# Conditioned linear layer with gated low-rank update, using seven-product block multiplication

A Trainium2 kernel in raw Bass, and a series of changes to it. Each change is traced through the code, then its result is given.

The kernel cuts the first half of the base weights into eight units; for each unit the tensor engine transposes four quads into PSUM banks, the scalar and vector engines split three of them into upper and lower fp16 parts, and four sums T1 to T4 are formed, whose lower parts Pool subtracts. Each of 32 steps then lifts conditioned blocks (cond, copy_a, s_upper, s_lower) and runs seven products for each of two halves, which copy_p and finish combine into four tiles per half. Units 4 to 7 are interleaved with the products of step 0, so PSUM banks such as BX[1], BD, BZ and BY[0] serve both quads and other work. The sync queue loads rows and tiles and stores results. Every engine runs its own in-order stream, and only counting semaphores such as w_tr, w_first, w_lo, p_copied and t_done order one engine against another.

## The inputs

The reference program's inputs, by name, type and shape:

~~~text
x: float32 [32, 128, 2048]
itok_B_0_30: int32 [32]
L0_cond_weights: float32 [32, 128, 128]
L0_ffn_W_base: float32 [2048, 2048]
L0_ffn_b_base: float32 [2048]
L0_ffn_W_gate: float32 [8, 2048]
L0_ffn_A: float32 [8, 16, 2048]
L0_ffn_B: float32 [8, 2048, 16]
~~~

## The kernel

This version passes the check below. Parts that the changes do not touch are left out, as marked.

~~~python
from contextlib import ExitStack
import concourse.bass as bass
from concourse import mybir
P = 128
NB = 32
T = 2048
O = 2048
NP = NB // 2
KH = T // 2
C4 = 4
Q = C4 * P
NSTEP = 2 * NP
E, R = 8, 16
ER = E * R
HW = ER + E
NU = 8
SCALING = 16.0 / R
TOP = 2.0 ** 14
TOP_X = 2.0 ** 13
TOP_W = 2.0 ** 12
TOP_A = 2.0 ** 13
EXP_MASK = 0x7F800000
TINY = 2.0 ** -60
Y_DOWN = 2.0 ** -22
Y_UNIT = 2.0 ** -4
ALU = mybir.AluOpType
ACT = mybir.ActivationFunctionType
# ... lines 28 to 32 left out
AX_X = mybir.AxisListType.X
NPROD = 7
# ... lines 35 to 37 left out
SLOTS = 9
WHOLE = 3
NXR = 6
def adaln_ffn_kernel(nc, x, idx, w_cond, w_base, b_base, w_gate, a_lora, b_lora, out):
    part_dram = nc.dram_tensor("part_scratch", [NB, P, O], F32, kind="Internal").ap()
    h_dram = nc.dram_tensor("h_scratch", [NP, P, 2 * HW], F32, kind="Internal").ap()
    ft_dram = nc.dram_tensor("ft_scratch", [P, 3 * 2 * C4 * HW], F16, kind="Internal").ap()
    bt_dram = nc.dram_tensor("bt_scratch", [P, 2 * O], F16, kind="Internal").ap()
    wt_dram = nc.dram_tensor("wt_scratch", [NPROD, 2, P, 2, C4, Q], F16, kind="Internal").ap()
    inv_dram = nc.dram_tensor("inv_scratch", [P, O], BF16, kind="Internal").ap()
    with ExitStack() as ctx:
        def sb(name, shape, dt=F32):
            return ctx.enter_context(nc.sbuf_tensor(name, shape, dt))
        def bank(name):
            return ctx.enter_context(nc.psum_tensor(name, [P, Q], F32))
        def sem(name):
            return ctx.enter_context(nc.semaphore(name))
        TT = sb("TT", [P, NPROD, 2, 2, C4, Q], F16)
        FT = sb("FT", [P, 3, 2, C4 * HW], F16)
        BT = sb("BT", [P, 2, O], F16)
        bias = BT[:, :, :].rearrange("p s o -> p (s o)").bitcast(F32)
        inv_w = sb("inv_w", [P, O], BF16)
        X = sb("x", [P, 2, KH])
        XP = sb("x_parts", [P, 2, 2, KH], F16)
        WC = sb("w_cond", [P, 2, P])
        WCP = sb("w_cond_parts", [P, 2, 2, P], F16)
        AF = sb("a_full", [P, 4, Q])
        SO = sb("s_parts", [P, SLOTS, 2, C4, P], F16)
        XR = sb("x_res", [P, NXR, Q])
        PC = sb("p_copies", [P, 3, Q])
        TM = sb("t_sums", [P, 2, Q])
# ... lines 69 to 74 left out
        NPIECE = 3
# ... lines 76 to 118 left out
        hw_max = sb("hw_max", [P, 2, 1])
        hw_clamped = sb("hw_clamped", [P, 2, 1])
        hw_pow2 = sb("hw_pow2", [P, 2, 1])
        hw_rpow2 = sb("hw_rpow2", [P, 2, 1])
        hw_inv = sb("hw_inv", [P, 2])
        BX = [bank("bank_x0"), bank("bank_x1")]
        BY = [bank("bank_y0"), bank("bank_y1")]
        BZ = bank("bank_z")
        BD = bank("bank_d")
        BC = bank("bank_c")
        BH = bank("bank_h")
        def bank_of(g, i):
            if g == NU // 2:
                return (BX[1], BD)[i % 2]
            if g > NU // 2:
                return (BX[1], BD, BZ, BY[0])[i]
            return (BX[0], BX[1], BY[0], BY[1])[i]
        xr_rows = XR[:, :, :].rearrange("p (s t) n -> p s (t n)", t=2)
        xp_rows = XP[:, :, :, :].rearrange("p a b n -> p (a b n)").bitcast(F32).rearrange("p (s n) -> p s n", s=2)
        af_rows = AF[:, :, :].rearrange("p (s t) n -> p s (t n)", t=2)
        early_rows = [xr_rows[:, 1, :], xr_rows[:, 2, :], bias[:, 0:KH], bias[:, KH:2 * KH]]
        def rows_of(g, i):
            if g < NU // 2:
                return early_rows[(2 * g + i) % 4]
            return (X, af_rows, xp_rows, af_rows)[g - NU // 2][:, i, :]
        slot_rows = SO[:, :, :, :, :].rearrange("p s a c n -> p s (a c n)").bitcast(F32)
        def c12_of(g):
            return slot_rows[:, 7, :] if g >= NU // 2 else PC[:, 0, :]
        def t_full(g, q):
            if g >= NU // 2:
                return {T1: slot_rows[:, 8, :], T3: late_words[:, 784:1296], T2: XR[:, 4, :], T4: XR[:, 5, :]}[q]
            return {T1: PC[:, 1, :], T3: PC[:, 2, :], T2: TM[:, 0, :], T4: TM[:, 1, :]}[q]
        WINDOWS = []
        for g in range(NU):
            WINDOWS += [(g, (0, 1, 2, 3))] if g == WHOLE else [(g, (0, 1)), (g, (2, 3))]
        SAVED = (B11, B22, B21, T1, T3, T2, T4)
        full = [AF[:, 2 * i:2 * i + 2, :].rearrange("p a n -> p (a n)") for i in range(2)]
        def window_of(n):
            return WINDOWS[n - 1] if 0 < n <= len(WINDOWS) else (None, ())
        def window_ahead(n):
            return WINDOWS[n] if n < len(WINDOWS) else (None, ())
        def halves(row, chunks):
            return row.rearrange("p (a n) -> p a n", a=2)[:, :, chunks[0] * P:(chunks[-1] + 1) * P]
# ... lines 162 to 170 left out
        F_WORDS = 2 * C4 * HW
# ... lines 172 to 273 left out
        NJ = O // P
# ... lines 275 to 285 left out
        P1_COPY, P5_COPY, U2_COPY, P4_COPY = range(4)
        def n_copy(n, s, i):
            return 4 * (2 * n + s) + i + 1
        C11, C12, C21, C22 = range(4)
        def n_tile(n, s, c):
            return 4 * (2 * n + s) + c + 1
        def n_s(n, q):
            return NPROD * n + q + 1
# ... lines 294 to 310 left out
        def _(sp):
            def load_x(n):
                p, k = pair(n)
                sp.dma_start(X[:, :, :], x[2 * p:2 * p + 2, :, k * KH:(k + 1) * KH].rearrange("b p t -> p b t")
                             ).then_inc(x_in, 16)
                for i in range(2):
                    b = 2 * p + i
                    row = sp.value_load(idx_sb[0:1, b:b + 1], min_val=0, max_val=w_cond.shape[0] - 1)
                    sp.dma_start(WC[:, i, :], w_cond[bass.ds(row, 1)].rearrange("a c d -> c (a d)")
                                 ).then_inc(wc_in, 16)
            def load_rows(g):
                k, u = g // NU, g % NU
                s, r = u // 4, u % 4
                for i in range(2):
                    o = s * KH + i * Q + r * P
                    at = (2 * g + i) % 4 + 4 * (g // (NU // 2))
                    sp.dma_start(rows_of(g, i), w_base[o:o + P, k * KH:(k + 1) * KH]).then_inc(stage_in[at], 16)
# ... lines 328 to 349 left out
            def load_tile(m):
                n, j = m // 8, m % 8
                p, k = pair(n)
                i, o = tile_of(j)
                src = x if k == 0 else part_dram
                sp.dma_start(XR[:, xr_slot(m), :], src[2 * p + i, :, o:o + Q]).then_inc(xr_in[xr_slot(m)], 16)
            def store_tile(m):
                n, j = m // 8, m % 8
                p, k = pair(n)
                i, o = tile_of(j)
                if k == 1 and j < 4:
                    sp.wait_ge(d_added, 8 * (n - NP) + j + 1)
                else:
                    sp.wait_ge(r_added, m + 1)
                dst = part_dram if k == 0 else out
                sp.dma_start(dst[2 * p + i, :, o:o + Q], XR[:, xr_slot(m), :]).then_inc(xr_out[xr_slot(m)], 16)
# ... lines 366 to 382 left out
            for m in range(2, 4):
                load_tile(m)
            sp.wait_ge(s_lo, NPROD)
            load_rows(5)
            sp.wait_ge(b_lo, 1)
            sp.dma_start(bt_dram, BT_first).then_inc(bt_out, 16)
            sp.wait_ge(f_lo, 2)
            sp.dma_start(ft_dram, FT_second.rearrange("p f s n -> p (f s n)")).then_inc(ft_out, 16)
            sp.wait_ge(w_tr, 4 * 5)
            load_x(1)
            sp.wait_ge(ft_out, 16)
            load_rows(6)
            store_tile(0)
            sp.wait_ge(w_tr, 4 * 6)
            load_rows(7)
            for m in range(1, 4):
                store_tile(m)
            sp.wait_ge(w_sum_lo, 4 * NU)
            load_tile(4)
            load_tile(5)
            sp.wait_ge(h_ready, 1)
            sp.dma_start(h_dram[0], h[:, :, :].rearrange("p b n -> p (b n)")).then_inc(h_out, 16)
            for m in range(3):
                sp.wait_ge(xr_out[xr_slot(m)], xr_turn(m))
                load_tile(m + NXR)
            sp.wait_ge(xp_lo, 4)
            load_x(2)
            for n in range(NSTEP):
                p, k = pair(n)
                g, chunks = window_of(n)
                if n == NP - 1:
                    sp.wait_ge(h_done, NP)
                    sp.wait_ge(ft_out, 16)
# ... lines 416 to 464 left out
        def _(pool):
# ... lines 466 to 476 left out
            pool.wait_ge(consts, E + 2)
            def w_lower(g):
                u = g % NU
                for i, q in enumerate((T1, T3, T2, T4)):
                    pool.wait_ge(w_sum_hi, 4 * g + i + 1)
                    nc.gpsimd.tensor_tensor(t_dst(q, u, 1), quads(t_full(g, q)), t_dst(q, u, 0),
                                            ALU.subtract).then_inc(w_sum_lo, 1)
            def add_bias(m):
                _, o = tile_of(m % 8)
                pool.wait_ge(xr_in[xr_slot(m)], xr_turn(m))
                link(nc.gpsimd.tensor_tensor(XR[:, xr_slot(m), :], XR[:, xr_slot(m), :], bias[:, o:o + Q], ALU.add))
# ... lines 488 to 494 left out
            def split_f_lo(k, dst):
                pool.wait_ge(f_hi, k + 1)
                nc.gpsimd.tensor_tensor(dst[:, 0:2, 1, :].rearrange("p f (c n) -> p f c n", n=HW),
                                        F12[k].rearrange("p (f c) n -> p f c n", f=2),
                                        dst[:, 0:2, 0, :].rearrange("p f (c n) -> p f c n", n=HW), ALU.subtract)
                nc.gpsimd.tensor_tensor(dst[:, 2, 1, :].rearrange("p (c n) -> p c n", n=HW), F21[k],
                                        dst[:, 2, 0, :].rearrange("p (c n) -> p c n", n=HW),
                                        ALU.subtract).then_inc(f_lo, 1)
            def add_r(m):
                n, j = m // 8, m % 8
                if n >= NP:
                    if j >= 4:
                        pool.wait_ge(d_added, 8 * (n - NP) + j + 1)
                    else:
                        pool.wait_ge(xr_in[xr_slot(m)], xr_turn(m))
                pool.wait_ge(r_ready, m + 1)
                nc.gpsimd.tensor_tensor(XR[:, xr_slot(m), :], XR[:, xr_slot(m), :], TM[:, m % 2, :],
                                        ALU.add).then_inc(r_added, 1)
# ... lines 513 to 516 left out
                    b_staged.rearrange("p (e j r) -> p e j r", e=E, j=NJ)[:, :, k * (NJ // 4):(k + 1) * (NJ // 4), :])
            part.then_inc(b_reordered, 1)
            for g in range(4):
                w_lower(g)
            pool.wait_ge(a_copied, 4)
            pool.wait_ge(f_full, 2)
            for k in range(2):
                ins = nc.gpsimd.tensor_tensor(F21[k], F12[k][:, C4:2 * C4, :], F12[k][:, 0:C4, :], ALU.subtract)
            ins.then_inc(f_sum, 1)
            split_f_lo(0, FT[:, :, :, :])
            split_f_lo(1, FT_second)
            pool.wait_ge(bias_in, 16)
            add_bias(0)
            add_bias(1)
            w_lower(4)
            add_r(0)
            add_bias(2)
            w_lower(5)
            add_r(1)
            add_bias(3)
            w_lower(6)
            add_r(2)
            add_r(3)
            w_lower(7)
            for n in range(NSTEP):
                if n < NP:
                    begin = 4 if n == 0 else 0
                    g, chunks = window_of(n)
                    for c in chunks[1:3]:
                        add_up(g, c)
                    add_bias(8 * n + begin)
                    for j in range(begin, 8):
                        if j < 7:
                            add_bias(8 * n + j + 1)
                        add_r(8 * n + j)
                        if j == 0 and len(chunks) > 2:
                            add_up(g, chunks[3])
                else:
                    for j in range(8):
                        add_r(8 * n + j)
        @block.scalar
        def _(act):
            def split_x_hi(n, i):
                if i == 0:
                    act.wait_ge(x_scaled, n + 1)
                    g, chunks = window_of(n - 1)
                    if chunks:
                        act.wait_ge(bg_tr, n_chunk(g, chunks[-1]))
                    if n == 1:
                        act.wait_ge(w_tr, 4 * 7)
                else:
                    act.wait_ge(xs_added, n + 1)
                nc.scalar.activation(XP[:, 0, i, :], X[:, i, :], ACT.Copy, scale=xw_scale[:, i:i + 1])
                nc.scalar.activation(WCP[:, 0, i, :], WC[:, i, :], ACT.Copy,
                                     scale=xw_scale[:, 2 + i:3 + i]).then_inc(xp_hi, 1)
            def copy_a(n, u):
                act.wait_ge(cond_done, 4 * n + u + 1)
                if n > 0 and u == 0:
                    act.wait_ge(s_lo, NPROD * n)
                if n == 1 and u == 0:
                    act.wait_ge(w_tr, 4 * NU)
                g, chunks = window_of(n - 1)
                if chunks and u in (0, 2):
                    act.wait_ge(bg_lo, n_chunk(g, chunks[-2 + u // 2]))
                nc.scalar.activation(AF[:, u, :], BC[:, :], ACT.Copy, scale=Y_DOWN).then_inc(af_copied, 1)
            af_of = {A11: 0, S1: 1, A12: 2, S2: 0, A22: 3, S4: 2, S3: 1}
            def s_upper(n, q):
                m = NPROD * n + q
                if n == 1 and q == S1:
                    act.wait_ge(w_sum_lo, 4 * (NU - 1) + 1)
                if m >= SLOTS:
                    before = m - SLOTS
                    act.wait_ge(prod_done, n_prod(before // NPROD, 1, before % NPROD))
                if q == S2:
                    act.wait_ge(s_sums, 3 * n + 1)
# ... lines 592 to 595 left out
                else:
                    act.wait_ge(af_copied, 4 * n + (U_A11, U_S1, U_A12, None, U_A22)[q] + 1)
                nc.scalar.activation(SO[:, slot(n, q), 0, :, :], quads(AF[:, af_of[q], :]), ACT.Copy).then_inc(s_hi, 1)
            def copy_p(n, s, i):
                par = n % 2
                src, q, at, row = ((BX[s], 0, 0, 0), (BY[1], 1, 1, 1), (BX[s], 3, 0, 0), (BZ, 4, 2, 1))[i]
                act.wait_ge(prod_done, n_prod(n, s, q))
                before = 2 * n + s - 1
                if i == P1_COPY and before >= 0:
                    act.wait_ge(t_done, n_tile(before // 2, before % 2, C12))
                elif i == U2_COPY:
                    act.wait_ge(t_done, n_tile(n, s, C11))
                elif i == P5_COPY and before >= 0:
                    act.wait_ge(t_done, n_tile(before // 2, before % 2, C22))
                elif i == P4_COPY and before >= 0:
                    act.wait_ge(t_done, n_tile(before // 2, before % 2, C21))
                nc.scalar.activation(PC[:, at, :], src[:, :], ACT.Copy,
                                     scale=y_inv[:, par, row:row + 1]).then_inc(p_copied, 1)
            def sum_rows(g):
                k, u = g // NU, g % NU
                for i in range(2):
                    at = (2 * g + i) % 4 + 4 * (g // (NU // 2))
                    act.wait_ge(stage_in[at], 16 * (g % (NU // 2) // 2 + 1))
                    junk_at = ((B22, B11) if g >= NU // 2 else (B11, T1))[i]
                    ins = nc.scalar.activation(TT[:, junk_at, u // 4, :, :, u % 4 * P:(u % 4 + 1) * P],
                                               rows_of(g, i).rearrange("p (a c n) -> p a c n", a=2, c=C4), ACT.Abs,
                                               accum_out=row_sum[:, g % 2, i:i + 1])
                ins.then_inc(w_sums, 1)
            def w_upper_first(g):
                k, u = g // NU, g % NU
                s, r = u // 4, u % 4
                act.wait_ge(w_spread, g + 1)
                nc.scalar.copy(inv_w[:, s * KH:(s + 1) * KH].rearrange("p (i n) -> p i n", i=2)[:, :, r * P:(r + 1) * P],
                               BH[:, 0:2 * P].rearrange("p (i n) -> p i n", i=2)).then_inc(w_inv, 1)
                act.wait_ge(w_tr, 4 * g + 1)
                if g > 0:
                    act.wait_ge(w_sum, 4 * g - 2)
                nc.scalar.activation(c12_of(g), bank_of(g, 0)[:, :], ACT.Copy).then_inc(w_first, 1)
                upper(g, 1, B11)
            def upper(g, i, q):
                act.wait_ge(w_tr, 4 * g + i + 1)
                nc.scalar.activation(t_dst(q, g % NU, 0), quads(bank_of(g, i)[:, :]), ACT.Copy).then_inc(w_first, 1)
            def w_upper_rest(g):
                upper(g, 2, B22)
                upper(g, 3, B21)
                for i, q in enumerate((T1, T3, T2, T4)):
                    act.wait_ge(w_sum, 4 * g + i + 1)
                    if g == NU // 2:
                        if q in (T1, T3):
                            act.wait_ge(f_lo, i + 1)
                        elif q == T2:
                            act.wait_ge(b_lo, 1)
                        else:
                            act.wait_ge(bt_out, 16)
                    nc.scalar.activation(t_dst(q, g % NU, 0), quads(t_full(g, q)), ACT.Copy).then_inc(w_sum_hi, 1)
            def w_upper(g):
                w_upper_first(g)
                w_upper_rest(g)
            def sum_rows_ahead(g):
                if g == 0:
                    act.wait_ge(w_sum_lo, 4 * NU)
                if g > 0:
                    for part in range(2):
# ... lines 659 to 672 left out
            def copy_inv_ahead(g):
                act.wait_ge(bg_spread, g + 1)
                if g > 0:
                    act.wait_ge(bg_inv_out, 16 * g)
                nc.scalar.copy(inv_piece, BD[:, 0:2 * P]).then_inc(bg_inv, 1)
            def copy_chunk(g, c):
                act.wait_ge(bg_tr, n_chunk(g, c))
                if g == WHOLE and c >= 2:
                    act.wait_ge(bg_lo, n_chunk(g, c - 2))
                else:
                    act.wait_ge(s_lo, NPROD * (n_window(g, c) + 1))
                nc.scalar.activation(full[c % 2][:, 0:Q], BD[:, :], ACT.Copy).then_inc(bg_copied, 1)
            def upper_chunk(g, c):
                first_chunks = [(unit, chunks[0]) for unit, chunks in WINDOWS]
# ... lines 687 to 693 left out
                nc.scalar.activation(pieces[:, at, :, :], full[c % 2][:, P:8 * P].rearrange("p (q n) -> p q n", q=NPROD),
                                     ACT.Copy).then_inc(bg_hi, 1)
            def load_weights(s, q):
                act.wait_ge(prod_done, n_prod(NP - 1, s, q))
# ... lines 698 to 703 left out
            def lift_s(n, u, q):
                copy_a(n, u)
                s_upper(n, q)
            def split_f_hi(k, dst):
                nc.scalar.activation(dst[:, 0:2, 0, :].rearrange("p f (c n) -> p f c n", n=HW),
                                     F12[k].rearrange("p (f c) n -> p f c n", f=2), ACT.Copy)
                nc.scalar.activation(dst[:, 2, 0, :].rearrange("p (c n) -> p c n", n=HW), F21[k],
                                     ACT.Copy).then_inc(f_hi, 1)
            def copy_features(j):
                act.wait_ge(a_tr, j + 1)
                nc.scalar.activation(F12[j // 2][:, j % 2 * C4:(j % 2 + 1) * C4, 0:ER], quads(BZ[:, :]),
                                     ACT.Copy).then_inc(a_copied, 1)
            sum_rows(0)
            sum_rows(1)
# ... lines 718 to 746 left out
            for k in range(2):
                nc.scalar.activation(F12[k][:, :, ER:HW],
                                     BC[:, k * 8 * E:(k + 1) * 8 * E].rearrange("p (c n) -> p c n", c=8),
                                     ACT.Copy).then_inc(f_full, 1)
            act.wait_ge(agb_spread, 2)
            nc.scalar.copy(inv_b[:, :], BD[:, 0:ER]).then_inc(agb_inv, 1)
            s_upper(0, S4)
            s_upper(0, S3)
            nc.scalar.activation(BT_first[:, 0:O], b_transposed, ACT.Copy, scale=b_scale[:, 0:1]).then_inc(b_hi, 1)
            act.wait_ge(f_sum, 1)
            act.wait_ge(cond_done, 4)
            split_f_hi(0, FT[:, :, :, :])
            copy_p(0, 0, P1_COPY)
            split_f_hi(1, FT_second)
            w_upper_first(4)
            copy_p(0, 0, P5_COPY)
            sum_rows(5)
            w_upper_rest(4)
            copy_p(0, 0, U2_COPY)
            copy_p(0, 0, P4_COPY)
            w_upper_first(5)
            sum_rows(6)
            w_upper_rest(5)
            sum_rows(7)
            w_upper(6)
            w_upper_first(7)
            split_x_hi(1, 0)
            split_x_hi(1, 1)
            w_upper_rest(7)
            copy_p(0, 1, P1_COPY)
            copy_p(0, 1, P5_COPY)
            lift_s(1, U_A11, A11)
            lift_s(1, U_S1, S1)
            copy_p(0, 1, U2_COPY)
            lift_s(1, U_A12, A12)
            s_upper(1, S2)
            lift_s(1, U_A22, A22)
            sum_rows_ahead(0)
            copy_p(0, 1, P4_COPY)
            scale_rows_ahead(*window_ahead(0))
            s_upper(1, S4)
            s_upper(1, S3)
            for n in range(1, NSTEP):
# ... lines 790 to 820 left out
                if n >= NP:
                    act.wait_ge(hwT_filled, n - NP + 1)
                    nc.scalar.activation(hwT[:, 0, :], BD[:, 0:2 * P], ACT.Copy).then_inc(hwT_hi, 1)
                if whole:
                    copy_chunk(g, chunks[3])
# ... lines 826 to 877 left out
        def _(dve):
# ... lines 879 to 886 left out
            def find_maxima(n):
                if n > 0:
                    dve.wait_ge(amax_tr, n)
                dve.wait_ge(x_in, 16 * (n + 1))
                nc.vector.tensor_reduce(amax[:, 0:2], X[:, :, :], AX_X, ALU.max, apply_absolute_value=True)
                dve.wait_ge(wc_in, 32 * (n + 1))
                nc.vector.tensor_reduce(amax[:, 2:4], WC[:, :, :], AX_X, ALU.max,
                                        apply_absolute_value=True).then_inc(amax_ready, 1)
            def find_top(n):
                dve.wait_ge(amax_tr, n + 1)
                link(nc.vector.tensor_reduce(amax_top[:, :], BC[0:4, 0:P], AX_X, ALU.max))
                power_of_two(top_pow2[:, :], amax_top[:, :], top_clamped[:, :])
                if n > 0:
                    dve.wait_ge(amax_spread, n)
                nc.vector.tensor_scalar(top_diag[:, :], ident[0:4, 0:4], top_pow2[:, :], None,
                                        ALU.mult).then_inc(amax_top_ready, 1)
# ... lines 903 to 910 left out
            def split_x_lo(n, i):
                dve.wait_ge(xp_hi, 2 * n + i + 1)
                nc.vector.scalar_tensor_tensor(out=XP[:, 1, i, :], in0=X[:, i, :], scalar=xw_scale[:, i:i + 1],
                                               in1=XP[:, 0, i, :], op0=ALU.mult, op1=ALU.subtract)
                nc.vector.scalar_tensor_tensor(out=WCP[:, 1, i, :], in0=WC[:, i, :], scalar=xw_scale[:, 2 + i:3 + i],
                                               in1=WCP[:, 0, i, :], op0=ALU.mult, op1=ALU.subtract).then_inc(xp_lo, 1)
            af_of = {A11: 0, S1: 1, A12: 2, S2: 0, A22: 3, S4: 2, S3: 1}
            def s_lower(n, q):
                dve.wait_ge(s_hi, n_s(n, q))
                nc.vector.tensor_tensor(SO[:, slot(n, q), 1, :, :], quads(AF[:, af_of[q], :]), SO[:, slot(n, q), 0, :, :],
                                        ALU.subtract).then_inc(s_lo, 1)
# ... lines 922 to 924 left out
            def sum_s4_s3(n):
# ... lines 926 to 929 left out
                nc.vector.tensor_tensor(AF[:, 1, :], AF[:, 3, :], AF[:, 0, :], ALU.subtract).then_inc(s_sums, 1)
            def finish(n, s, c):
                m = 8 * n + 4 * s + c
                src, at, q, copy, op = ((BY[0], 0, 2, P1_COPY, ALU.add), (BY[1], 0, 5, U2_COPY, ALU.add),
                                        (BX[s], 2, 6, P4_COPY, ALU.subtract), (BX[s], 1, 6, P5_COPY, ALU.add))[c]
                _, o = tile_of(m % 8)
                dve.wait_ge(prod_done, n_prod(n, s, q))
                if n == NP and c == C11:
                    dve.wait_ge(inv_in[s], 16)
                dve.wait_ge(p_copied, n_copy(n, s, copy))
                if m >= 2:
                    dve.wait_ge(r_added, m - 1)
                nc.vector.scalar_tensor_tensor(out=TM[:, m % 2, :], in0=src[:, :],
                                               scalar=y_inv[:, n % 2, c // 2:c // 2 + 1],
                                               in1=PC[:, at, :], op0=ALU.mult, op1=op).then_inc(t_done, 1)
                dve.wait_ge(t_done, m + 1)
                nc.vector.tensor_tensor(TM[:, m % 2, :], TM[:, m % 2, :], inv_w[:, o:o + Q],
                                        ALU.mult).then_inc(r_ready, 1)
# ... lines 948 to 1027 left out
            def w_scales(g):
                dve.wait_ge(w_sums, g + 1)
                power_of_two(row_pow2[:, :], row_sum[:, g % 2, :], row_clamped[:, :])
                link(nc.vector.reciprocal(row_rpow2[:, :], row_pow2[:, :]))
                if g > 1:
                    dve.wait_ge(w_tr, 4 * (g - 1))
                if g > 0:
                    dve.wait_ge(w_spread, g)
                for i in range(2):
                    nc.vector.tensor_scalar(diag[g % 2][:, i, :], ident[:, :], row_rpow2[:, i:i + 1], TOP_W,
                                            ALU.mult, ALU.mult)
                    ins = nc.vector.tensor_scalar(diag_inv[:, i, :], ident[:, :], row_pow2[:, i:i + 1], 1.0 / TOP_W,
                                                  ALU.mult, ALU.mult)
                ins.then_inc(w_diag, 1)
            def lower(g, q, src):
                nc.vector.scalar_tensor_tensor(out=t_dst(q, g, 1), in0=quads(src[:, :]), scalar=1.0,
                                               in1=t_dst(q, g, 0), op0=ALU.mult, op1=ALU.subtract).then_inc(w_lo, 1)
            def w_sums_and_lower(g):
                w_first_sum(g)
                w_other_sums(g)
            def w_first_sum(g):
                q11 = bank_of(g, 1)
                dve.wait_ge(w_first, 4 * g + 2)
                if g > 0:
                    dve.wait_ge(w_sum_lo, 4 * g - 3)
                nc.vector.tensor_tensor(t_full(g, T1), c12_of(g), q11[:, :], ALU.subtract).then_inc(w_sum, 1)
                lower(g, B11, q11)
            def w_other_sums(g):
                q22, q21 = [bank_of(g, i) for i in (2, 3)]
                dve.wait_ge(w_first, 4 * g + 3)
                if g > 0:
                    dve.wait_ge(w_sum_lo, 4 * g - 2)
                nc.vector.tensor_tensor(t_full(g, T3), q22[:, :], c12_of(g), ALU.subtract).then_inc(w_sum, 1)
                if g > 0:
                    dve.wait_ge(w_sum_lo, 4 * g - 1)
                dve.wait_ge(w_sum, 4 * g + 1)
                nc.vector.tensor_tensor(t_full(g, T2), q22[:, :], t_full(g, T1), ALU.subtract).then_inc(w_sum, 1)
                lower(g, B22, q22)
                dve.wait_ge(w_first, 4 * g + 4)
                if g > 0:
                    dve.wait_ge(w_sum_lo, 4 * g)
                dve.wait_ge(w_sum, 4 * g + 3)
                nc.vector.tensor_tensor(t_full(g, T4), t_full(g, T2), q21[:, :], ALU.subtract).then_inc(w_sum, 1)
                lower(g, B21, q21)
# ... lines 1072 to 1105 left out
            def copy_b(j):
                dve.wait_ge(b_tr, j + 1)
                nc.vector.tensor_copy(
                    b_transposed.rearrange("q (k p j) -> q j k p", k=4, j=NJ)[:, C4 * j:C4 * (j + 1), :, :],
                    quads(BD[:, :]).rearrange("q c (k p) -> q c k p", k=4)).then_inc(b_copied, 1)
            w_scales(0)
            find_maxima(0)
# ... lines 1113 to 1140 left out
            agb_scales(2)
            nc.vector.tensor_scalar(b_scale[:, :], agb_rpow2[:, :], TOP, None, ALU.mult)
            nc.vector.tensor_scalar(agb_diag_inv[:, 0:P], ident[:, :], agb_pow2[:, :], 1.0 / TOP,
                                    ALU.mult, ALU.mult).then_inc(agb_diag, 1)
            s_lower(0, A12)
            s_lower(0, S2)
            sum_s4_s3(0)
            s_lower(0, A22)
            s_lower(0, S4)
            s_lower(0, S3)
            w_scales(4)
            dve.wait_ge(b_hi, 1)
            nc.vector.scalar_tensor_tensor(out=BT_first[:, O:2 * O], in0=b_transposed, scalar=b_scale[:, :],
                                           in1=BT_first[:, 0:O], op0=ALU.mult, op1=ALU.subtract).then_inc(b_lo, 1)
            w_first_sum(4)
            w_scales(5)
            w_other_sums(4)
            dve.wait_ge(w_sum_lo, 4 * (NU // 2))
            finish(0, 0, C11)
            w_first_sum(5)
            find_maxima(1)
            w_scales(6)
            w_other_sums(5)
            finish(0, 0, C12)
            w_first_sum(6)
            w_scales(7)
            w_other_sums(6)
            find_top(1)
            finish(0, 0, C21)
            finish(0, 0, C22)
            w_first_sum(7)
            scale_x(1)
            w_other_sums(7)
            split_x_lo(1, 0)
            split_x_lo(1, 1)
            features(0)
            finish(0, 1, C11)
            s_lower(1, A11)
            s_lower(1, S1)
            sum_s2(1)
            s_lower(1, A12)
            s_lower(1, S2)
            sum_s4_s3(1)
            s_lower(1, A22)
            finish(0, 1, C12)
            scales_ahead(0)
            s_lower(1, S4)
            s_lower(1, S3)
            find_maxima(2)
            finish(0, 1, C21)
            finish(0, 1, C22)
            for n in range(1, NSTEP):
                more, second = n + 1 < NSTEP, n >= NP
# ... lines 1194 to 1265 left out
                if second:
                    add_delta(n, 6)
                    add_delta(n, 7)
                finish(n, 1, C21)
                finish(n, 1, C22)
        @block.tensor
        def _(pe):
            def three(dst, lhs, rhs, start, stop, chained=False):
                nc.tensor.matmul(dst, lhs[0], rhs[0], start=start, stop=False, skip_group_check=chained)
                nc.tensor.matmul(dst, lhs[0], rhs[1], start=False, stop=False, skip_group_check=chained)
                return nc.tensor.matmul(dst, lhs[1], rhs[0], start=False, stop=stop, skip_group_check=chained)
            def spread(g):
                pe.wait_ge(w_diag, g + 1)
                if g > 0:
                    pe.wait_ge(w_inv, g)
                for i in range(2):
                    mm = nc.tensor.matmul(BH[:, i * P:(i + 1) * P], ones[:, :], diag_inv[:, i, :], start=True, stop=True)
                mm.then_inc(w_spread, 1)
            def w_quad(g, i):
                def consumed(unit, what):
                    if what == 0:
                        pe.wait_ge(w_first, 4 * unit + 1)
                    else:
                        pe.wait_ge(w_lo, 3 * unit + what)
                late_unit = NU // 2
                if 0 < g < late_unit or g > late_unit + 1:
                    consumed(g - 1, i)
                elif g == late_unit and i == 1:
                    pe.wait_ge(agb_inv, 2)
                elif g == late_unit and i >= 2:
                    consumed(g, i - 2)
                elif g == late_unit + 1 and i < 2:
                    consumed(g - 1, i + 2)
                elif g == late_unit + 1 and i == 2:
                    pe.wait_ge(p_copied, n_copy(0, 0, P4_COPY))
                elif g == late_unit + 1 and i == 3:
                    pe.wait_ge(t_done, n_tile(0, 0, C11))
                block_of, half = ((1, 0), (0, 0), (1, 1), (0, 1))[i]
                rows = rows_of(g, block_of)
                for c in range(C4):
                    mm = nc.tensor.matmul(bank_of(g, i)[:, c * P:(c + 1) * P],
                                          rows[:, half * Q + c * P:half * Q + (c + 1) * P],
                                          diag[g % 2][:, block_of, :], start=True, stop=True)
                mm.then_inc(w_tr, 1)
            def w_quads(g):
                spread(g)
                for i in range(4):
                    w_quad(g, i)
            def cond(n, u):
                i, half = ((0, 0), (1, 0), (0, 1), (1, 1))[u]
                pe.wait_ge(xp_lo, 2 * n + 1 + i)
                if n > 0 or u > 0:
                    pe.wait_ge(af_copied, 4 * n + u)
                for c in range(C4):
                    ts = slice(half * Q + c * P, half * Q + (c + 1) * P)
                    mm = three(BC[:, c * P:(c + 1) * P], [XP[:, s, i, ts] for s in range(2)],
                               [WCP[:, s, i, :] for s in range(2)], True, True)
                mm.then_inc(cond_done, 1)
            def product(n, s, q):
                before = 2 * n + s - 1
                if s == 0:
                    pe.wait_ge(s_lo, n_s(n, q))
                if n == 0:
                    unit = NU // 2 * (s + 1) - 1
                    if q == 0:
                        pe.wait_ge(w_lo, 3 * unit + 1)
                    elif q == 1:
                        pe.wait_ge(w_lo, 3 * unit + 3)
                        pe.wait_ge(w_sum_lo, 4 * unit + 1)
                    elif q == 3:
                        pe.wait_ge(w_sum_lo, 4 * unit + 3)
                    elif q == 4:
                        pe.wait_ge(w_sum_lo, 4 * unit + 4)
                if n == NP:
                    pe.wait_ge(t_in[s][q], 16)
                if q == 0 and n > 0:
                    pe.wait_ge(t_done, n_tile(n - 1, s, C22))
                elif q == 1 and before >= 0:
                    pe.wait_ge(t_done, n_tile(before // 2, before % 2, C12))
                elif q == 2 and before >= 0:
                    pe.wait_ge(t_done, n_tile(before // 2, before % 2, C11))
                elif q == 3:
                    pe.wait_ge(p_copied, n_copy(n, s, P1_COPY))
                elif q == 4 and before >= 0:
                    pe.wait_ge(p_copied, n_copy(before // 2, before % 2, P4_COPY))
                elif q == 5:
                    pe.wait_ge(p_copied, n_copy(n, s, P5_COPY))
                elif q == 6:
                    pe.wait_ge(p_copied, n_copy(n, s, U2_COPY))
                dst = (BX[s], BY[1], BY[0], BX[s], BZ, BY[1], BX[s])[q]
                opens = q in (0, 1, 2, 4)
                for c in range(C4):
                    mm = three(dst[:, :], [SO[:, slot(n, q), part, c, :] for part in range(2)],
                               [TT[:, q, s, part, c, :] for part in range(2)],
                               opens and c == 0, c == C4 - 1, q not in (2, 4))
                mm.then_inc(prod_done, 1)
# ... lines 1362 to 1365 left out
            def transpose_maxima(n):
                pe.wait_ge(amax_ready, n + 1)
                if n > 0:
                    pe.wait_ge(af_copied, 4 * n)
                nc.tensor.transpose(BC[0:4, 0:P], amax[:, :], ident[:, :]).then_inc(amax_tr, 1)
            def spread_maxima(n):
                pe.wait_ge(amax_top_ready, n + 1)
                nc.tensor.matmul(BC[:, P:P + 4], ones[0:4, :], top_diag[:, :],
                                 start=True, stop=True).then_inc(amax_spread, 1)
            def make_features(n):
                pe.wait_ge(s_lo, n_s(n, A22))
                if n == NP:
                    pe.wait_ge(ft_in, 16)
                if n > 0:
                    pe.wait_ge(h_ready, n)
                if n > NP:
                    pe.wait_ge(d_added, 8 * (n - NP))
                for i, terms in enumerate((((A11, 0), (A12, 1)), ((S1, 0), (A22, 2)))):
                    for t, (q, f) in enumerate(terms):
                        for c in range(C4):
                            mm = three(BH[:, i * HW:(i + 1) * HW], [SO[:, slot(n, q), part, c, :] for part in range(2)],
                                       [FT[:, f, part, c * HW:(c + 1) * HW] for part in range(2)],
                                       t == c == 0, t == 1 and c == C4 - 1)
                mm.then_inc(h_done, 1)
# ... lines 1390 to 1424 left out
            def transpose_a(j):
                if j > 0:
                    pe.wait_ge(a_copied, j)
                for c in range(C4):
                    ts = slice(j * Q + c * P, j * Q + (c + 1) * P)
# ... lines 1430 to 1460 left out
            transpose_a(3)
            w_quads(3)
            cond(0, U_A12)
            product(0, 0, 0)
            cond(0, U_A22)
            pe.wait_ge(g_scaled, 1)
            pe.wait_ge(af_copied, 4)
            for c in range(16):
                mm = nc.tensor.transpose(BC[:, c * E:(c + 1) * E], g_staged[:, c * P:(c + 1) * P], ident[0:E, 0:E])
            mm.then_inc(g_tr, 1)
            pe.wait_ge(agb_diag, 3)
            pe.wait_ge(b_copied, 4)
            nc.tensor.matmul(BD[:, 0:P], ones[:, :], agb_diag_inv[:, 0:P], start=True, stop=True).then_inc(agb_spread, 1)
            product(0, 0, 1)
            spread(4)
            w_quad(4, 0)
            w_quad(4, 1)
            product(0, 0, 2)
            w_quad(4, 2)
            w_quad(4, 3)
            product(0, 0, 3)
            pe.wait_ge(a_copied, 4)
            product(0, 0, 4)
            spread(5)
            w_quad(5, 0)
            w_quad(5, 1)
            product(0, 0, 5)
            w_quad(5, 2)
            w_quad(5, 3)
            spread(6)
            w_quad(6, 0)
            w_quad(6, 1)
            product(0, 0, 6)
            w_quad(6, 2)
            w_quad(6, 3)
            pe.wait_ge(f_full, 2)
            transpose_maxima(1)
            w_quads(7)
            spread_maxima(1)
            pe.wait_ge(f_lo, 1)
            pe.wait_ge(w_inv, NU)
            make_features(0)
            for q in range(NPROD):
                product(0, 1, q)
                if 0 < q < 5:
                    cond(1, (None, U_A11, U_S1, U_A12, U_A22)[q])
            spread_ahead(0)
            for n in range(1, NSTEP):
                more, second = n + 1 < NSTEP, n >= NP
                g, chunks = window_of(n)
                ahead, ahead_chunks = window_ahead(n)
                product(n, 0, 0)
                if chunks:
                    turn_chunk(g, chunks[0])
# ... lines 1515 to 1541 left out
_INS = ['x', 'itok_B_0_30', 'L0_cond_weights', 'L0_ffn_W_base', 'L0_ffn_b_base', 'L0_ffn_W_gate', 'L0_ffn_A',
        'L0_ffn_B']
_OUTS = [((NB, P, O), 'float32')]
def kernel(**inputs):
# ... lines 1546 to 1551 left out
    for name in _INS:
        a = _np.ascontiguousarray(inputs[name])
        arrays[f"in_{name}_dram"] = a
        args.append(nc.dram_tensor(f"in_{name}_dram", a.shape, _mybir.dt.from_np(a.dtype), kind="ExternalInput").ap())
    for i, (shape, dtype) in enumerate(_OUTS):
        dt = _mybir.dt.from_np(_np.dtype(dtype))
        args.append(nc.dram_tensor(f"out_{i}_dram", shape, dt, kind="ExternalOutput").ap())
# ... lines 1559 to 1563 left out
~~~

## The check

Each version is built for the chip and then run in the instruction-level simulator with its race detector on. The run must end, and the outputs must be finite and agree with the reference within bounds. A version can fail by a data race (a PSUM bank conflict among them), a semaphore race, a deadlock, NaN or inf, wrong values, a read of memory that it has not written, or a refusal by the build. The simulator fills memory that was never written with NaN and refuses most reads of bytes that still belong to an earlier tile.

## Change 1, to the kernel above

~~~diff
--- before.py
+++ after.py
@@ -757,22 +757,21 @@
             act.wait_ge(cond_done, 4)
             split_f_hi(0, FT[:, :, :, :])
             copy_p(0, 0, P1_COPY)
+            nc.scalar.activation(BT_first[:, 0:O], b_transposed, ACT.Copy, scale=b_scale[:, 0:1]).then_inc(b_hi, 1)
             split_f_hi(1, FT_second)
             w_upper_first(4)
             copy_p(0, 0, P5_COPY)
             sum_rows(5)
             w_upper_rest(4)
             copy_p(0, 0, U2_COPY)
+            w_upper(5)
             copy_p(0, 0, P4_COPY)
-            w_upper_first(5)
             sum_rows(6)
-            w_upper_rest(5)
+            w_upper(6)
             sum_rows(7)
-            w_upper(6)
-            w_upper_first(7)
             split_x_hi(1, 0)
             split_x_hi(1, 1)
-            w_upper_rest(7)
+            w_upper(7)
             copy_p(0, 1, P1_COPY)
             copy_p(0, 1, P5_COPY)
             lift_s(1, U_A11, A11)
~~~

The change adds a scalar-engine write of BT_first[:, 0:O], with its b_hi increment, after copy_p(0, 0, P1_COPY), moves copy_p(0, 0, P4_COPY) behind w_upper(5), and makes the w_upper calls for units 5 and 7 whole. Two things are to be checked: whether that write of BT_first is ordered against its readers, and whether every w_tr count that w_upper(5) awaits is reachable before P4_COPY.

The kernel already has `nc.scalar.activation(BT_first[:, 0:O], b_transposed, ...)` before `act.wait_ge(f_sum, 1)`, and the diff leaves it there, so ACT makes this write of the range twice. The first write satisfies `dve.wait_ge(b_hi, 1)`; DVE then reads the range, and the store to bt_dram follows b_lo, so no reader awaits the second write. The two writes are unordered as well. Between them ACT waits for f_sum 1, cond_done 4 and product(0, 0, 0). Pool raises f_sum behind a_copied 4 and f_full 2, and PE raises the other two; none stands behind b_hi or b_lo. The second write of BT_first therefore races with the first. The operands, and so the values, are equal; the race detector still asks for a wait or an explicit drain between two overlapping writes of the scalar engine.

A later fault lies at the second place. w_upper(5) awaits w_tr 23, from w_quad(5, 2), which waits `p_copied, n_copy(0, 0, P4_COPY)` = 4. That fourth copy now stands behind w_upper(5) on ACT, which closes a circle. The race is met first because the second write precedes w_upper(5) in ACT's stream.

Verdict: it fails with a data race.

Result: the version failed with a data race.

~~~text
RaceCondition: Single-core race (core 0)
WRITE(TT) without proper synchronization with prior op WRITE(TT) which is Activation instruction #73, but this WRITE is only synchronized with Activation instructions through #69.
Prior Instruction I-3718 : ACT Activation out=[dt.float16@TT_set+36864:[[57344, 128], [1, 2048]]] in=[dt.float32@TT_set+14336:[[28672, 128], [1, 2048]], 0, dt.float32@b_scale_set:[[1, 128], [1, 1]], 0] func=ActivationFunctionType.Copy  update:S[b_hi]++1
Current Instruction I-3725 : ACT Activation out=[dt.float16@TT_set+36864:[[57344, 128], [1, 2048]]] in=[dt.float32@TT_set+14336:[[28672, 128], [1, 2048]], 0, dt.float32@b_scale_set:[[1, 128], [1, 1]], 0] func=ActivationFunctionType.Copy  update:S[b_hi]++1
~~~

## Change 2, to the kernel above

~~~diff
--- before.py
+++ after.py
@@ -128,9 +128,7 @@
         BC = bank("bank_c")
         BH = bank("bank_h")
         def bank_of(g, i):
-            if g == NU // 2:
-                return (BX[1], BD)[i % 2]
-            if g > NU // 2:
+            if g >= NU // 2:
                 return (BX[1], BD, BZ, BY[0])[i]
             return (BX[0], BX[1], BY[0], BY[1])[i]
         xr_rows = XR[:, :, :].rearrange("p (s t) n -> p s (t n)", t=2)
@@ -392,14 +390,13 @@
             load_x(1)
             sp.wait_ge(ft_out, 16)
             load_rows(6)
-            store_tile(0)
             sp.wait_ge(w_tr, 4 * 6)
             load_rows(7)
-            for m in range(1, 4):
-                store_tile(m)
             sp.wait_ge(w_sum_lo, 4 * NU)
             load_tile(4)
             load_tile(5)
+            for m in range(4):
+                store_tile(m)
             sp.wait_ge(h_ready, 1)
             sp.dma_start(h_dram[0], h[:, :, :].rearrange("p b n -> p (b n)")).then_inc(h_out, 16)
             for m in range(3):
@@ -526,18 +523,16 @@
             split_f_lo(0, FT[:, :, :, :])
             split_f_lo(1, FT_second)
             pool.wait_ge(bias_in, 16)
+            w_lower(4)
             add_bias(0)
+            w_lower(5)
             add_bias(1)
-            w_lower(4)
-            add_r(0)
+            w_lower(6)
             add_bias(2)
-            w_lower(5)
-            add_r(1)
             add_bias(3)
-            w_lower(6)
-            add_r(2)
-            add_r(3)
             w_lower(7)
+            for m in range(4):
+                add_r(m)
             for n in range(NSTEP):
                 if n < NP:
                     begin = 4 if n == 0 else 0
@@ -762,8 +757,6 @@
             copy_p(0, 0, P5_COPY)
             sum_rows(5)
             w_upper_rest(4)
-            copy_p(0, 0, U2_COPY)
-            copy_p(0, 0, P4_COPY)
             w_upper_first(5)
             sum_rows(6)
             w_upper_rest(5)
@@ -773,6 +766,8 @@
             split_x_hi(1, 0)
             split_x_hi(1, 1)
             w_upper_rest(7)
+            copy_p(0, 0, U2_COPY)
+            copy_p(0, 0, P4_COPY)
             copy_p(0, 1, P1_COPY)
             copy_p(0, 1, P5_COPY)
             lift_s(1, U_A11, A11)
@@ -1155,24 +1150,24 @@
             w_first_sum(4)
             w_scales(5)
             w_other_sums(4)
-            dve.wait_ge(w_sum_lo, 4 * (NU // 2))
-            finish(0, 0, C11)
             w_first_sum(5)
             find_maxima(1)
             w_scales(6)
             w_other_sums(5)
-            finish(0, 0, C12)
+            find_top(1)
             w_first_sum(6)
             w_scales(7)
             w_other_sums(6)
-            find_top(1)
-            finish(0, 0, C21)
-            finish(0, 0, C22)
             w_first_sum(7)
             scale_x(1)
             w_other_sums(7)
+            dve.wait_ge(w_sum_lo, 4 * (NU // 2))
+            finish(0, 0, C11)
             split_x_lo(1, 0)
             split_x_lo(1, 1)
+            finish(0, 0, C12)
+            finish(0, 0, C21)
+            finish(0, 0, C22)
             features(0)
             finish(0, 1, C11)
             s_lower(1, A11)
@@ -1288,18 +1283,12 @@
                     else:
                         pe.wait_ge(w_lo, 3 * unit + what)
                 late_unit = NU // 2
-                if 0 < g < late_unit or g > late_unit + 1:
+                if g > 0 and g != late_unit:
                     consumed(g - 1, i)
                 elif g == late_unit and i == 1:
                     pe.wait_ge(agb_inv, 2)
-                elif g == late_unit and i >= 2:
-                    consumed(g, i - 2)
-                elif g == late_unit + 1 and i < 2:
-                    consumed(g - 1, i + 2)
-                elif g == late_unit + 1 and i == 2:
-                    pe.wait_ge(p_copied, n_copy(0, 0, P4_COPY))
-                elif g == late_unit + 1 and i == 3:
-                    pe.wait_ge(t_done, n_tile(0, 0, C11))
+                elif g == late_unit and i == 2:
+                    pe.wait_ge(a_copied, 4)
                 block_of, half = ((1, 0), (0, 0), (1, 1), (0, 1))[i]
                 rows = rows_of(g, block_of)
                 for c in range(C4):
@@ -1332,6 +1321,8 @@
                     elif q == 1:
                         pe.wait_ge(w_lo, 3 * unit + 3)
                         pe.wait_ge(w_sum_lo, 4 * unit + 1)
+                    elif q == 2:
+                        pe.wait_ge(w_lo, 3 * NU)
                     elif q == 3:
                         pe.wait_ge(w_sum_lo, 4 * unit + 3)
                     elif q == 4:
@@ -1475,28 +1466,16 @@
             spread(4)
             w_quad(4, 0)
             w_quad(4, 1)
-            product(0, 0, 2)
             w_quad(4, 2)
             w_quad(4, 3)
-            product(0, 0, 3)
-            pe.wait_ge(a_copied, 4)
-            product(0, 0, 4)
-            spread(5)
-            w_quad(5, 0)
-            w_quad(5, 1)
-            product(0, 0, 5)
-            w_quad(5, 2)
-            w_quad(5, 3)
-            spread(6)
-            w_quad(6, 0)
-            w_quad(6, 1)
-            product(0, 0, 6)
-            w_quad(6, 2)
-            w_quad(6, 3)
+            w_quads(5)
             pe.wait_ge(f_full, 2)
             transpose_maxima(1)
+            w_quads(6)
+            spread_maxima(1)
             w_quads(7)
-            spread_maxima(1)
+            for q in range(2, NPROD):
+                product(0, 0, q)
             pe.wait_ge(f_lo, 1)
             pe.wait_ge(w_inv, NU)
             make_features(0)
~~~

The change spreads unit 4's quads over four banks as well, and moves products 2 to 6 of product(0, 0, q), with their copies, finishes, add_r and store_tile calls, behind the late units. Two things are to be checked: whether BY[0] and BZ pass between quads and products only after their last readers, and whether the new order on all engines leaves no cycle of waits.

Quad 2 of unit 3 leaves BY[0] at w_lo 11; product(0, 0, 1), issued before w_quad(4, 3), waits for 12. BZ is read by copy_features, and w_quad(4, 2) waits `a_copied, 4`. Units 5 to 7 wait through `consumed(g - 1, i)` for the same bank's quad one unit earlier. product(0, 0, 2) waits `w_lo, 3 * NU` = 24: unit 7's B22 has left BZ at 23 and its B21 has left BY[0] at 24, so products 2 and 4 find their banks read.

The late units need no product beyond 1. ACT's U2 and P4 copies follow w_upper_rest(7), DVE's finishes follow w_other_sums(7), Pool's add_r follows w_lower(7), and load_rows(7) stands behind w_tr 24 and no r_added. transpose_maxima(1) precedes w_quads(6), and find_top(1) precedes w_first_sum(6), so spread_maxima(1) is served. With w_lo at 24, product 2 gives C11, whose t_done 1 releases U2, which releases product 6. add_r(0) and add_r(1) release C21 and C22, and the stores take r_added 1 to 4. The chain closes no circle.

Verdict: it passes the check.

Result: the version passed the check.

## Change 3, on top of change 2

~~~diff
--- before.py
+++ after.py
@@ -1277,18 +1277,17 @@
                     mm = nc.tensor.matmul(BH[:, i * P:(i + 1) * P], ones[:, :], diag_inv[:, i, :], start=True, stop=True)
                 mm.then_inc(w_spread, 1)
             def w_quad(g, i):
-                def consumed(unit, what):
+                back = 2 if g >= NU // 2 else 4
+                first_unit = NU // 2 if g >= NU // 2 else 0
+                owner = 4 * g + i - back
+                if owner >= 4 * first_unit:
+                    unit, what = owner // 4, owner % 4
                     if what == 0:
                         pe.wait_ge(w_first, 4 * unit + 1)
                     else:
                         pe.wait_ge(w_lo, 3 * unit + what)
-                late_unit = NU // 2
-                if g > 0 and g != late_unit:
-                    consumed(g - 1, i)
-                elif g == late_unit and i == 1:
+                elif g == NU // 2 and i == 1:
                     pe.wait_ge(agb_inv, 2)
-                elif g == late_unit and i == 2:
-                    pe.wait_ge(a_copied, 4)
                 block_of, half = ((1, 0), (0, 0), (1, 1), (0, 1))[i]
                 rows = rows_of(g, block_of)
                 for c in range(C4):
@@ -1317,7 +1316,7 @@
                 if n == 0:
                     unit = NU // 2 * (s + 1) - 1
                     if q == 0:
-                        pe.wait_ge(w_lo, 3 * unit + 1)
+                        pe.wait_ge(w_lo, 3 * unit + 1 + s)
                     elif q == 1:
                         pe.wait_ge(w_lo, 3 * unit + 3)
                         pe.wait_ge(w_sum_lo, 4 * unit + 1)
~~~

The change rewrites the waits in w_quad to name the quad two back for late units and four back for early ones, drops the a_copied wait, and raises one w_lo count in product. Two things are to be checked: whether w_quad(4, 2) writes BZ only after copy_features has read it, and whether the two-back waits are reachable and cover each reuse of the four late banks.

copy_features reads BZ and raises a_copied. Pool waits `a_copied, 4` before it raises f_sum, and ACT passes `act.wait_ge(f_sum, 1)` before w_upper_first(4). For w_quad(4, 2) owner is 16 + 2 - 2 = 16, so PE waits w_first 17, the first w_first increment of w_upper_first(4). That count implies all four reads of BZ.

In units 5 to 7 a bank's holder is the quad four back. Quad (g, 0) waits w_lo 3(g-1)+2; that lower waited w_first 4(g-1)+3, past the +1 that frees BX[1]. Quad (g, 1) waits w_lo 3(g-1)+3, which covers BD at +1, and, since PE waits in order, BZ at +2 and BY[0] at +3 for the next two quads. In unit 4, BD keeps agb_inv 2, and the w_lo 12 of product(0, 0, 1) freed BY[0].

Each awaited consumer needs w_tr only up to its own quad: 17 for w_first 17, 18 for w_lo 13. w_lo 16 also needs w_sum_lo 17, from unit 4. product(0, 1, 0) waits w_lo 23, below the 24 that product(0, 0, 2) has already awaited.

Verdict: it passes the check.

Result: the version passed the check.

## Change 4, to the kernel above

~~~diff
--- before.py
+++ after.py
@@ -1476,27 +1476,23 @@
             w_quad(4, 0)
             w_quad(4, 1)
             product(0, 0, 2)
-            w_quad(4, 2)
-            w_quad(4, 3)
             product(0, 0, 3)
             pe.wait_ge(a_copied, 4)
             product(0, 0, 4)
+            w_quad(4, 2)
+            w_quad(4, 3)
+            product(0, 0, 5)
             spread(5)
             w_quad(5, 0)
             w_quad(5, 1)
-            product(0, 0, 5)
+            product(0, 0, 6)
+            pe.wait_ge(f_full, 2)
+            transpose_maxima(1)
             w_quad(5, 2)
             w_quad(5, 3)
-            spread(6)
-            w_quad(6, 0)
-            w_quad(6, 1)
-            product(0, 0, 6)
-            w_quad(6, 2)
-            w_quad(6, 3)
-            pe.wait_ge(f_full, 2)
-            transpose_maxima(1)
+            w_quads(6)
+            spread_maxima(1)
             w_quads(7)
-            spread_maxima(1)
             pe.wait_ge(f_lo, 1)
             pe.wait_ge(w_inv, NU)
             make_features(0)
~~~

The change reorders the tensor engine's stream: products 3 to 6 come earlier among the quads of units 4 and 5, transpose_maxima(1) precedes w_quad(5, 2), and spread_maxima(1) precedes w_quads(7). Two things are to be checked: whether amax_ready can reach 2 before w_quad(5, 2) is issued, and whether find_top(1) can raise amax_top_ready to 2 before any tensor-engine work of unit 7.

DVE raises amax_ready to 2 in find_maxima(1), behind finish(0, 0, C11) and w_first_sum(5). C11 needs product 2 and the P1 copy. w_first_sum(5) needs w_first 22, hence w_tr 22 from w_quad(5, 1), and w_sum_lo 17 from unit 4. On ACT the U2 and P4 copies precede w_upper_first(5); they need products 3 and 4 and t_done 1, none of which follows w_quad(5, 0). Product 6 takes p_copied 3 from U2. load_x(1) waits w_tr 20, raised by w_quad(4, 3). No step needs w_tr 23, so transpose_maxima(1) runs; w_quad(5, 2) then waits p_copied 4 for BZ, and w_quad(5, 3) waits t_done 1 for BY[0].

find_top(1) waits amax_tr 2 and follows w_other_sums(6), which needs w_tr 28, the last quad of w_quads(6). Ahead of it w_scales(7) waits w_sums 8, w_tr 24 and w_spread 7. sum_rows(7) reads what load_rows(7) brings, behind w_tr 24 and store_tile(0), whose r_added 1 follows C11. w_spread 7 comes from spread(6). None of this needs spread(7) or a quad of unit 7, so amax_top_ready reaches 2 in time.

Verdict: it passes the check.

Result: the version passed the check.

## Change 5, on top of change 2

~~~diff
--- before.py
+++ after.py
@@ -129,7 +129,7 @@
         BH = bank("bank_h")
         def bank_of(g, i):
             if g >= NU // 2:
-                return (BX[1], BD, BZ, BY[0])[i]
+                return (BX[1], BD)[i % 2]
             return (BX[0], BX[1], BY[0], BY[1])[i]
         xr_rows = XR[:, :, :].rearrange("p (s t) n -> p s (t n)", t=2)
         xp_rows = XP[:, :, :, :].rearrange("p a b n -> p (a b n)").bitcast(F32).rearrange("p (s n) -> p s n", s=2)
@@ -390,8 +390,11 @@
             load_x(1)
             sp.wait_ge(ft_out, 16)
             load_rows(6)
+            store_tile(0)
             sp.wait_ge(w_tr, 4 * 6)
             load_rows(7)
+            for m in range(1, 4):
+                store_tile(m)
             sp.wait_ge(w_sum_lo, 4 * NU)
             load_tile(4)
             load_tile(5)
~~~

The change puts the late units' quads into two alternating banks, BX[1] and BD, and adds store_tile(0) ahead of load_rows(7) and the other three stores directly behind it, while the later loop over all four stores stays. Two things are to be checked: whether w_quad's waits hold quads 2 and 3 until quads 0 and 1 of the same unit are consumed, and whether r_added can reach 1 before load_rows(7) is issued.

For unit 4, w_quad waits `agb_inv, 2` at i = 1 and `a_copied, 4` at i = 2, and has no wait at i = 0 or 3. Units 5 to 7 wait on `consumed(g - 1, i)`, the same quad number one unit earlier. Under `(BX[1], BD)[i % 2]`, w_quad(4, 0) and w_quad(4, 2) both write BX[1]. ACT reads quad 0 with `nc.scalar.activation(c12_of(g), bank_of(g, 0)[:, :], ACT.Copy)` after w_tr 17, while PE goes on to w_quad(4, 2) without awaiting w_first 17. The read and the four matmuls share one bank and all its partitions, unordered. The Trainium skill's page "PSUM — Partial Sum Buffer" describes this as a collision error with wrong data; a quad 2 that lands first also replaces quad 0.

The second place holds a circle. store_tile(0) waits r_added 1. Pool's add_r(0) follows w_lower(7), which needs w_quads(7), then w_diag 8 from w_scales(7), then w_sums 8 from sum_rows(7), then load_rows(7), issued behind store_tile(0). That stops ACT at sum_rows(7), behind w_upper_rest(5); unit 4's quads come earlier, so the bank conflict is met first.

Verdict: it fails with a data race.

Result: the version failed with a data race.

~~~text
PsumBankConflict: PSUM bank conflict (core 0): Activation READ(bank_x1) and the earlier PE WRITE(bank_x1) both use PSUM bank 1, partitions 0-31, and nothing orders them: the earlier instruction is PE instruction #211 and engine Activation is only synchronized with PE instructions through #203. Two engines may not access one 2048-byte PSUM bank within the same 32-partition quadrant at the same time, reads included and whether or not their bytes overlap (here partitions 0-127 on PE and 0-127 on Activation): the bank is one single-ported RAM per partition and the hardware does not arbitrate. On trn2 the NEFF runs to completion and NRT reports TRAINIUM_NC_ERROR_TYPE_PSUM_COLLISION (NRT_EXEC_COMPLETED_WITH_ERR, code 1004), a colliding read can return corrupted data and a colliding Activation or DVE write is mostly dropped; measured for every pairing of a PE write, an Activation read or write and a DVE read or write in one block, clean across quadrants and across banks. Order the two with a semaphore wait, or put them on different banks. (neuron-cc's scheduler fences such pairs, in a pass concourse does not run; Tile serializes the accesses to each PSUM bank.)
[cut]
~~~
